# A change to a kernel

A Trainium2 kernel in raw Bass. Each change is traced through the code before it is run; then its result is given, and at the end why.

## The inputs

From the reference program:

~~~python
kernel_name = 'mk_dlrm_tower_d1_rec_r8_4f7285'
~~~

The reference program's inputs, by name, type and shape:

~~~text
r_dense_features: float32 [2048, 128]
ids: int32 [2048, 26]
tbl_0: float32 [1250, 128]
tbl_1: float32 [125000, 128]
tbl_2: float32 [1250, 128]
tbl_3: float32 [1000, 128]
tbl_4: float32 [1250, 128]
tbl_5: float32 [1000, 128]
tbl_6: float32 [1250, 128]
tbl_7: float32 [1250, 128]
tbl_8: float32 [1250, 128]
tbl_9: float32 [1250, 128]
tbl_10: float32 [1000, 128]
tbl_11: float32 [1250, 128]
tbl_12: float32 [1000, 128]
tbl_13: float32 [12500, 128]
tbl_14: float32 [1250, 128]
tbl_15: float32 [1000, 128]
tbl_16: float32 [1000, 128]
tbl_17: float32 [1250, 128]
tbl_18: float32 [1000, 128]
tbl_19: float32 [12500, 128]
tbl_20: float32 [12500, 128]
tbl_21: float32 [1250, 128]
tbl_22: float32 [1250, 128]
tbl_23: float32 [12500, 128]
tbl_24: float32 [12500, 128]
tbl_25: float32 [12500, 128]
W_top1: float32 [607, 512]
b_top1: float32 [512]
W_top2: float32 [512, 256]
b_top2: float32 [256]
W_top3: float32 [256, 1]
~~~

## The kernel

This version passes the check below.

~~~python
import concourse.bass as bass
from concourse import mybir
from contextlib import ExitStack
P = 128
QUAD = 32
def dlrm_tower_kernel(nc, dense, ids, tables, W1, b1, W2, b2, W3, y):
    fp32 = mybir.dt.float32
    ALU = mybir.AluOpType
    ACT = mybir.ActivationFunctionType
    B, D = dense.shape
    F = len(tables)
    N = F + 1
    H1, H2 = W2.shape
    TILES = B // P
    PAIR_ROWS = N * (N - 1) // 2
    GROUP = 4
    GROUPS = -(-N // GROUP)
    LANES = P // QUAD
    MQ = -(-(N - 1) // LANES)
    UNITS = 4
    UG = P // LANES // UNITS
    BANK = 512
    GB = BANK // P
    HC1, HC2 = H1 // P, H2 // P
    def columns(q):
        return min(MQ, N - 1 - MQ * q)
    def rows_of_chunk(mm):
        return QUAD * sum(mm < columns(q) for q in range(LANES))
    def pair_row(n, m):
        return D + n * (2 * N - n - 1) // 2 + (m - n - 1)
    def group_size(k):
        return min(GROUP, N - GROUP * k)
    pair_runs = []
    for n in range(N - 1):
        for q in range(LANES):
            lo = max(0, n - MQ * q)
            if lo < columns(q):
                pair_runs.append((n, lo, columns(q), q))
    ctx = ExitStack()
    with ctx:
        def sb(name, shape, dt=fp32):
            return ctx.enter_context(nc.sbuf_tensor(name, shape, dt))
        def pb(name, shape):
            return ctx.enter_context(nc.psum_tensor(name, shape, fp32))
        def sem(name):
            return ctx.enter_context(nc.semaphore(name))
        idx = sb("idx", [P, 2, F], mybir.dt.int32)
        ident = sb("ident", [P, P])
        w_dense = sb("w_dense", [D, H1])
        w_dense2 = sb("w_dense2", [D, H1])
        w_pair = sb("w_pair", [P, MQ, H1])
        w2_sb = sb("w2_sb", [P, HC1, H2])
        w3_sb = sb("w3_sb", [P, HC2])
        b1_sb = sb("b1_sb", [P, HC1])
        b2_sb = sb("b2_sb", [P, HC2])
        emb = sb("emb", [P, 2, N, D])
        featT = sb("featT", [D, 2, P, QUAD])
        denseT = sb("denseT", [D, 2, P])
        pairs = sb("pairs", [P, 2, MQ, P])
        h1 = sb("h1", [P, 2, HC1, P])
        h2 = sb("h2", [P, 2, HC2, P])
        y_sb = sb("y_sb", [P, TILES])
        ps_t = pb("ps_t", [P, 2, GROUP, P])
        ps_g = pb("ps_g", [P, 2, UG, P])
        ps_m = pb("ps_m", [P, 2, BANK])
        s_wd, s_wp, s_w2 = (sem(n) for n in ("s_wd", "s_wp", "s_w2"))
        s_gather = [[sem(f"s_gather{b}_{k}") for k in range(GROUPS)] for b in range(2)]
        s_idx = [sem(f"s_idx{b}") for b in range(2)]
        s_dense = [sem(f"s_dense{b}") for b in range(2)]
        s_open = sem("s_open")
        s_out = sem("s_out")
        s_ident0, s_ident, s_zero, s_zero_feat, s_wsum = (
            sem(n) for n in ("s_ident0", "s_ident", "s_zero", "s_zero_feat", "s_wsum"))
        s_tr, s_gram, s_p1, s_p2, s_py = (sem(n) for n in ("s_tr", "s_gram", "s_p1", "s_p2", "s_py"))
        s_tr_v, s_tr_a, s_dt = sem("s_tr_v"), sem("s_tr_a"), sem("s_dt")
        s_gram_v, s_gram_a = sem("s_gram_v"), sem("s_gram_a")
        s_h1_v, s_h1_a, s_h2_v, s_h2_a, s_y = (
            sem(n) for n in ("s_h1_v", "s_h1_a", "s_h2_v", "s_h2_a", "s_y"))
        block = ctx.enter_context(nc.Block())
        dense_t = dense.rearrange("(p t) d -> t p d", t=TILES)
        ids_t = ids.rearrange("(p t) f -> t p f", t=TILES)
        def unit_move(b, u, j, q):
            c = columns(q)
            m0 = (N - 1) * j + MQ * q
            s0 = u * UG * LANES + j
            return (pairs[QUAD * q:QUAD * (q + 1), b, 0:c, s0:s0 + LANES * (UG - 1) + 1:LANES]
                    .rearrange("p m g -> p g m"),
                    ps_g[QUAD * j:QUAD * (j + 1), u % 2, :, m0:m0 + c])
        def both_tiles(eng, tile):
            for b in range(2):
                tile(0, b, True)
            with eng.Fori(1, TILES // 2) as i:
                for b in range(2):
                    tile(i, b, False)
        @block.sync
        def _(sp):
            def load_tile(i, b):
                sp.dma_start(idx[:, b, :], ids_t[2 * i + b]).then_inc(s_idx[b], 16)
                sp.dma_start(emb[:, b, 0, :], dense_t[2 * i + b]).then_inc(s_dense[b], 16)
            for b in range(2):
                load_tile(0, b)
            sp.dma_start(w_dense[:], W1[0:D, :]).then_inc(s_wd, 16)
            sp.dma_start(w_dense2[:], W1[D + PAIR_ROWS:D + PAIR_ROWS + D, :]).then_inc(s_wd, 16)
            sp.dma_start(w2_sb[:], W2.rearrange("(c p) n -> p c n", p=P)).then_inc(s_w2, 16)
            with nc.allow_non_contiguous_dma(reason="bias and last-layer vectors, 4 bytes a partition"):
                sp.dma_start(b1_sb[:], b1.rearrange("(c p) -> p c", p=P)).then_inc(s_w2, 16)
                sp.dma_start(b2_sb[:], b2.rearrange("(c p) -> p c", p=P)).then_inc(s_w2, 16)
                sp.dma_start(w3_sb[:], W3.rearrange("(c p) o -> p (c o)", p=P)).then_inc(s_w2, 16)
            sp.wait_ge(s_zero, 1)
            for n, lo, hi, q in pair_runs:
                r = pair_row(n, 1 + MQ * q + lo)
                part = QUAD * q + n
                sp.dma_start(w_pair[part:part + 1, lo:hi, :],
                             W1[r:r + hi - lo, :].rearrange("(a r) h -> a r h", a=1)).then_inc(s_wp, 16)
            with sp.Fori(1, TILES // 2) as i:
                for b in range(2):
                    sp.wait_ge(s_tr, (2 * i + b - 1) * GROUPS)
                    load_tile(i, b)
            sp.wait_ge(s_y, TILES)
            sp.dma_start(y.rearrange("(p t) o -> p (t o)", t=TILES), y_sb[:]).then_inc(s_out, 16)
            sp.wait_ge(s_out, 16)
        @block.gpsimd
        def _(pool):
            def tile(i, b, first):
                t = 2 * i + b
                pool.wait_ge(s_idx[b], 16 * (i + 1))
                pool.sem_inc(s_open, 1)
                for k in range(GROUPS):
                    for n in range(max(1, GROUP * k), GROUP * k + group_size(k)):
                        pool.indirect_dma_start(
                            emb[:, b, n, :], None, tables[n - 1][:, :],
                            bass.IndirectOffsetOnAxis(ap=idx[:, b, n - 1:n], axis=0),
                        ).then_inc(s_gather[b][k], 16)
            pool.wait_ge(s_ident0, 1)
            pool.affine_select(out=ident[:], in_=ident[:], compare_op=ALU.not_equal, fill=1.0, base=0,
                               pattern=[[-1, P]], channel_multiplier=1).then_inc(s_ident, 1)
            both_tiles(pool, tile)
        @block.vector
        def _(dve):
            nc.vector.memset(w_pair[:], 0.0).then_inc(s_zero, 1)
            nc.vector.memset(featT[:, :, :, N:QUAD], 0.0).then_inc(s_zero_feat, 1)
            nc.vector.memset(ident[:], 0.0).then_inc(s_ident0, 1)
            dve.wait_ge(s_wd, 32)
            nc.vector.tensor_tensor(w_dense[:], w_dense[:], w_dense2[:], ALU.add).then_inc(s_wsum, 1)
            dve.wait_ge(s_w2, 64)
            def tile(i, b, first):
                t = 2 * i + b
                for k in range(GROUPS):
                    if (GROUPS * b + k) % 2 == 0:
                        if not first:
                            dve.wait_ge(s_p1, HC1 * (t - 1))
                        dve.wait_ge(s_tr, t * GROUPS + k + 1)
                        if k == 0:
                            nc.vector.tensor_copy(denseT[:, b, :], ps_t[:, GROUPS * b % 2, 0, :]).then_inc(s_dt, 1)
                        g = group_size(k)
                        nc.vector.tensor_copy(
                            featT[:, b, :, GROUP * k:GROUP * k + g].rearrange("p s f -> p f s"),
                            ps_t[:, (GROUPS * b + k) % 2, 0:g, :]).then_inc(s_tr_v, 1)
                for u in range(UNITS):
                    dve.wait_ge(s_gram, t * UNITS + u + 1)
                    for j in (0, 1):
                        for q in range(LANES):
                            nc.vector.tensor_copy(*unit_move(b, u, j, q)).then_inc(s_gram_v, 1)
                for c in range(1, HC1, 2):
                    dve.wait_ge(s_p1, HC1 * t + c + 1)
                    if not first:
                        dve.wait_ge(s_p2, HC2 * (t - 1))
                    nc.vector.tensor_scalar(h1[:, b, c, :], ps_m[:, 1, 0:P], b1_sb[:, c:c + 1], 0.0,
                                            ALU.add, ALU.max).then_inc(s_h1_v, 1)
                dve.wait_ge(s_p2, HC2 * t + 2)
                nc.vector.tensor_scalar(h2[:, b, 1, :], ps_m[:, 1, 0:P], b2_sb[:, 1:2], 0.0,
                                        ALU.add, ALU.max).then_inc(s_h2_v, 1)
            both_tiles(dve, tile)
        @block.scalar
        def _(act):
            act.wait_ge(s_w2, 64)
            def tile(i, b, first):
                t = 2 * i + b
                for k in range(GROUPS):
                    if (GROUPS * b + k) % 2 == 1:
                        if not first:
                            act.wait_ge(s_p1, HC1 * (t - 1))
                        act.wait_ge(s_tr, t * GROUPS + k + 1)
                        if k == 0:
                            nc.scalar.copy(denseT[:, b, :], ps_t[:, GROUPS * b % 2, 0, :]).then_inc(s_dt, 1)
                        g = group_size(k)
                        nc.scalar.copy(
                            featT[:, b, :, GROUP * k:GROUP * k + g].rearrange("p s f -> p f s"),
                            ps_t[:, (GROUPS * b + k) % 2, 0:g, :]).then_inc(s_tr_a, 1)
                for u in range(UNITS):
                    act.wait_ge(s_gram, t * UNITS + u + 1)
                    for j in (2, 3):
                        for q in range(LANES):
                            nc.scalar.copy(*unit_move(b, u, j, q)).then_inc(s_gram_a, 1)
                for c in range(0, HC1, 2):
                    act.wait_ge(s_p1, HC1 * t + c + 1)
                    if not first:
                        act.wait_ge(s_p2, HC2 * (t - 1))
                    nc.scalar.activation(h1[:, b, c, :], ps_m[:, 0, 0:P], ACT.Relu,
                                         bias=b1_sb[:, c:c + 1]).then_inc(s_h1_a, 1)
                act.wait_ge(s_p2, HC2 * t + 1)
                nc.scalar.activation(h2[:, b, 0, :], ps_m[:, 0, 0:P], ACT.Relu,
                                     bias=b2_sb[:, 0:1]).then_inc(s_h2_a, 1)
                act.wait_ge(s_py, t + 1)
                nc.scalar.copy(y_sb[:, bass.ds(t, 1)], ps_m[:, 0, 0:1]).then_inc(s_y, 1)
            both_tiles(act, tile)
        @block.tensor
        def _(pe):
            pe.wait_ge(s_ident, 1)
            def transposes(i, b, first):
                t = 2 * i + b
                for k in range(GROUPS):
                    kk = GROUPS * b + k
                    if kk >= 2 or not first:
                        pe.wait_ge(s_tr_v if kk % 2 == 0 else s_tr_a, i * GROUPS + kk // 2)
                    if k == 2:
                        pe.wait_ge(s_dt, t + 1)
                    landed = group_size(k) - (k == 0)
                    if k == 0:
                        pe.wait_ge(s_dense[b], 16 * (i + 1))
                    pe.wait_ge(s_gather[b][k], 16 * landed * (i + 1))
                    for x in range(group_size(k)):
                        last = nc.tensor.transpose(ps_t[:, kk % 2, x, :], emb[:, b, GROUP * k + x, :], ident[:])
                    last.then_inc(s_tr, 1)
            def tile(i, b, first):
                t = 2 * i + b
                transposes(i, b, first)
                pe.wait_ge(s_tr_v, i * GROUPS + (GROUPS * b + GROUPS + 1) // 2)
                pe.wait_ge(s_tr_a, i * GROUPS + (GROUPS * b + GROUPS) // 2)
                for u in range(UNITS):
                    if u >= 2 or not (first and b == 0):
                        pe.wait_ge(s_gram_v, (t * UNITS + u - 1) * 2 * LANES)
                        pe.wait_ge(s_gram_a, (t * UNITS + u - 1) * 2 * LANES)
                    for g in range(UG):
                        s0 = (u * UG + g) * LANES
                        last = nc.tensor.matmul(ps_g[:, u % 2, g, 0:LANES * (N - 1)],
                                                featT[:, b, s0:s0 + LANES, :],
                                                featT[:, b, s0:s0 + LANES, 1:N], start=True, stop=True)
                    last.then_inc(s_gram, 1)
                if first and b == 0:
                    pe.wait_ge(s_wsum, 1)
                    pe.wait_ge(s_wp, 16 * len(pair_runs))
                    pe.wait_ge(s_w2, 64)
                pe.wait_ge(s_dt, t + 1)
                pe.wait_ge(s_gram_v, (t + 1) * UNITS * 2 * LANES)
                pe.wait_ge(s_gram_a, (t + 1) * UNITS * 2 * LANES)
                for c in range(HC1):
                    if c >= 2:
                        pe.wait_ge(s_h1_v if c % 2 else s_h1_a, HC1 // 2 * t + c // 2)
                    elif not (first and b == 0):
                        pe.wait_ge(s_h2_v if c % 2 else s_y, t)
                    cols = slice(c * P, (c + 1) * P)
                    nc.tensor.matmul(ps_m[:, c % 2, 0:P], w_dense[:, cols], denseT[:, b, :], start=True, stop=False)
                    for mm in range(MQ):
                        rows = rows_of_chunk(mm)
                        last = nc.tensor.matmul(ps_m[:, c % 2, 0:P], w_pair[0:rows, mm, cols], pairs[0:rows, b, mm, :],
                                                start=False, stop=(mm == MQ - 1))
                    last.then_inc(s_p1, 1)
                pe.wait_ge(s_h1_a, HC1 // 2 * (t + 1))
                pe.wait_ge(s_h1_v, HC1 // 2 * (t + 1))
                for c2 in range(HC2):
                    for c in range(HC1):
                        last = nc.tensor.matmul(ps_m[:, c2, 0:P], w2_sb[:, c, c2 * P:(c2 + 1) * P], h1[:, b, c, :],
                                                start=(c == 0), stop=(c == HC1 - 1))
                    last.then_inc(s_p2, 1)
                pe.wait_ge(s_h2_a, t + 1)
                pe.wait_ge(s_h2_v, t + 1)
                for c2 in range(HC2):
                    last = nc.tensor.matmul(ps_m[:, 0, 0:1], h2[:, b, c2, :], w3_sb[:, c2:c2 + 1],
                                            start=(c2 == 0), stop=(c2 == HC2 - 1))
                last.then_inc(s_py, 1)
            both_tiles(pe, tile)
_F = 26
_INS = (['r_dense_features', 'ids'] + [f'tbl_{f}' for f in range(_F)]
        + ['W_top1', 'b_top1', 'W_top2', 'b_top2', 'W_top3'])
def kernel(**inputs):
    import numpy as _np
    import concourse.bacc as _bacc
    from concourse import mybir as _mybir
    from concourse.bass_utils import run_bass_kernel_spmd as _run
    nc = _bacc.Bacc("TRN2", target_bir_lowering=False, num_devices=1)
    arrays, args = {}, []
    for name in _INS:
        a = _np.ascontiguousarray(inputs[name])
        arrays[f"in_{name}_dram"] = a
        args.append(nc.dram_tensor(f"in_{name}_dram", a.shape, _mybir.dt.from_np(a.dtype), kind="ExternalInput").ap())
    batch = inputs['r_dense_features'].shape[0]
    out = nc.dram_tensor("out_0_dram", (batch, 1), _mybir.dt.float32, kind="ExternalOutput").ap()
    dlrm_tower_kernel(nc, args[0], args[1], args[2:2 + _F], *args[2 + _F:], out)
    r = _run(nc, [arrays], core_ids=[0])
    return r.results[0]["out_0_dram"]
~~~

## The check

Each version is built for the chip and then run in the instruction-level simulator with its race detector on. The run must end, and the outputs must be finite and agree with the reference within bounds. A version can fail by a data race, a semaphore race, a deadlock, NaN or inf, wrong values, a read of memory that it has not written, or a refusal by the build. The simulator fills memory that was never written with NaN and refuses most reads of bytes that still belong to an earlier tile.

## Change 1, to the kernel above

~~~diff
--- before.py
+++ after.py
@@ -4,7 +4,7 @@
 P = 128
 QUAD = 32
 def dlrm_tower_kernel(nc, dense, ids, tables, W1, b1, W2, b2, W3, y):
-    fp32 = mybir.dt.float32
+    fp32, fp32r, fp16, i32 = mybir.dt.float32, mybir.dt.float32r, mybir.dt.float16, mybir.dt.int32
     ALU = mybir.AluOpType
     ACT = mybir.ActivationFunctionType
     B, D = dense.shape
@@ -12,30 +12,57 @@
     N = F + 1
     H1, H2 = W2.shape
     TILES = B // P
+    PAIRS = TILES // 2
     PAIR_ROWS = N * (N - 1) // 2
-    GROUP = 4
-    GROUPS = -(-N // GROUP)
     LANES = P // QUAD
     MQ = -(-(N - 1) // LANES)
     UNITS = 4
     UG = P // LANES // UNITS
     BANK = 512
-    GB = BANK // P
     HC1, HC2 = H1 // P, H2 // P
+    LOOKUP = (13, 16, 19, 4, 6, 11, 17)
+    GROUPS = ((0, 1, 2, 3), (7, 8, 9, 10), (20, 21, 22, 23), (24, 25, 26, 5), (12, 15, 18, 14))
+    NG, GROUP, NL = len(GROUPS), len(GROUPS[0]), len(LOOKUP)
+    assert sorted(LOOKUP + sum(GROUPS, ())) == list(range(N)) and GROUPS[0][0] == 0
+    ROWS = tables[LOOKUP[0] - 1].shape[0]
+    assert all(tables[n - 1].shape[0] == ROWS for n in LOOKUP)
+    LC = -(-ROWS // P)
+    LP = ROWS // LC
+    assert LP * LC == ROWS
+    JOBS = [tuple(range(x, min(x + 2, NL))) for x in range(0, NL, 2)]
+    NJ = len(JOBS)
+    OHB = 4
+    def runs(features):
+        out, a = [], 0
+        while a < len(features):
+            e = a + 1
+            step = features[e] - features[a] if e < len(features) else 1
+            while e < len(features) and step > 0 and features[e] - features[e - 1] == step:
+                e += 1
+            out.append((a, features[a], features[e - 1] + 1, step if e > a + 1 else 1, e - a))
+            a = e
+        return out
     def columns(q):
         return min(MQ, N - 1 - MQ * q)
     def rows_of_chunk(mm):
         return QUAD * sum(mm < columns(q) for q in range(LANES))
     def pair_row(n, m):
         return D + n * (2 * N - n - 1) // 2 + (m - n - 1)
-    def group_size(k):
-        return min(GROUP, N - GROUP * k)
     pair_runs = []
     for n in range(N - 1):
         for q in range(LANES):
             lo = max(0, n - MQ * q)
             if lo < columns(q):
                 pair_runs.append((n, lo, columns(q), q))
+    def uses_of(jobs):
+        first = [("T", 0, k) for k in range(NG)]
+        second = [("T", 1, k) for k in range(NG)]
+        if not jobs:
+            return first + second
+        return first + [("J", 0)] + second + [("J", g) for g in range(1, NJ)]
+    PRO = [("J", g) for g in range(NJ)]
+    STEADY = len(uses_of(True))
+    assert len(PRO) % 2 == 0 and STEADY % 2 == 0
     ctx = ExitStack()
     with ctx:
         def sb(name, shape, dt=fp32):
@@ -44,8 +71,8 @@
             return ctx.enter_context(nc.psum_tensor(name, shape, fp32))
         def sem(name):
             return ctx.enter_context(nc.semaphore(name))
-        idx = sb("idx", [P, 2, F], mybir.dt.int32)
         ident = sb("ident", [P, P])
+        ident16 = sb("ident16", [P, P], fp16)
         w_dense = sb("w_dense", [D, H1])
         w_dense2 = sb("w_dense2", [D, H1])
         w_pair = sb("w_pair", [P, MQ, H1])
@@ -53,223 +80,447 @@
         w3_sb = sb("w3_sb", [P, HC2])
         b1_sb = sb("b1_sb", [P, HC1])
         b2_sb = sb("b2_sb", [P, HC2])
-        emb = sb("emb", [P, 2, N, D])
+        stage = sb("stage", [LP, 3, LC * D])
+        tab_h = sb("tab_h", [LP, NL, LC, D])
+        tab_l = sb("tab_l", [LP, NL, LC, D])
+        row_i = sb("row_i", [LP, LC], i32)
+        row = sb("row", [LP, LC])
+        ids_all = sb("ids_all", [P, TILES, F], i32)
+        ids16 = sb("ids16", [P, NL, TILES], fp16)
+        onehot = sb("onehot", [LP, OHB, LC, 2 * P])
+        stash = sb("stash", [D, NL, 2 * P])
+        idx = sb("idx", [P, 2, F], i32)
+        emb = sb("emb", [P, 2, NG, GROUP, D])
         featT = sb("featT", [D, 2, P, QUAD])
         denseT = sb("denseT", [D, 2, P])
-        pairs = sb("pairs", [P, 2, MQ, P])
-        h1 = sb("h1", [P, 2, HC1, P])
-        h2 = sb("h2", [P, 2, HC2, P])
+        pairs = sb("pairs", [P, MQ, P])
+        h1 = sb("h1", [P, HC1, P])
+        h2 = sb("h2", [P, HC2, P])
         y_sb = sb("y_sb", [P, TILES])
-        ps_t = pb("ps_t", [P, 2, GROUP, P])
+        ps_t = pb("ps_t", [P, 2, BANK])
         ps_g = pb("ps_g", [P, 2, UG, P])
-        ps_m = pb("ps_m", [P, 2, BANK])
-        s_wd, s_wp, s_w2 = (sem(n) for n in ("s_wd", "s_wp", "s_w2"))
-        s_gather = [[sem(f"s_gather{b}_{k}") for k in range(GROUPS)] for b in range(2)]
+        ps_m = pb("ps_m", [P, BANK])
+        ps_id = pb("ps_id", [P, 2, 2 * P])
+        s_wd, s_wp, s_w2, s_ids = sem("s_wd"), sem("s_wp"), sem("s_w2"), sem("s_ids")
+        s_stage = [sem(f"s_stage{x}") for x in range(3)]
+        s_gather = [[sem(f"s_gather{b}_{k}") for k in range(NG)] for b in range(2)]
         s_idx = [sem(f"s_idx{b}") for b in range(2)]
         s_dense = [sem(f"s_dense{b}") for b in range(2)]
         s_open = sem("s_open")
         s_out = sem("s_out")
-        s_ident0, s_ident, s_zero, s_zero_feat, s_wsum = (
-            sem(n) for n in ("s_ident0", "s_ident", "s_zero", "s_zero_feat", "s_wsum"))
+        s_zero, s_zero_feat, s_ident0, s_ident, s_ident16, s_row0, s_row, s_ids16, s_wsum = (
+            sem(n) for n in ("s_zero", "s_zero_feat", "s_ident0", "s_ident", "s_ident16", "s_row0", "s_row",
+                             "s_ids16", "s_wsum"))
+        s_tab_h, s_tab_l = sem("s_tab_h"), sem("s_tab_l")
         s_tr, s_gram, s_p1, s_p2, s_py = (sem(n) for n in ("s_tr", "s_gram", "s_p1", "s_p2", "s_py"))
-        s_tr_v, s_tr_a, s_dt = sem("s_tr_v"), sem("s_tr_a"), sem("s_dt")
+        s_id, s_looked = sem("s_id"), sem("s_looked")
+        s_use_v, s_use_a, s_dt = sem("s_use_v"), sem("s_use_a"), sem("s_dt")
+        s_onehot, s_placed = sem("s_onehot"), sem("s_placed")
         s_gram_v, s_gram_a = sem("s_gram_v"), sem("s_gram_a")
-        s_h1_v, s_h1_a, s_h2_v, s_h2_a, s_y = (
-            sem(n) for n in ("s_h1_v", "s_h1_a", "s_h2_v", "s_h2_a", "s_y"))
+        s_h1, s_h2, s_y = sem("s_h1"), sem("s_h2"), sem("s_y")
         block = ctx.enter_context(nc.Block())
         dense_t = dense.rearrange("(p t) d -> t p d", t=TILES)
         ids_t = ids.rearrange("(p t) f -> t p f", t=TILES)
-        def unit_move(b, u, j, q):
+        def unit_move(u, j, q):
             c = columns(q)
             m0 = (N - 1) * j + MQ * q
             s0 = u * UG * LANES + j
-            return (pairs[QUAD * q:QUAD * (q + 1), b, 0:c, s0:s0 + LANES * (UG - 1) + 1:LANES]
+            return (pairs[QUAD * q:QUAD * (q + 1), 0:c, s0:s0 + LANES * (UG - 1) + 1:LANES]
                     .rearrange("p m g -> p g m"),
                     ps_g[QUAD * j:QUAD * (j + 1), u % 2, :, m0:m0 + c])
-        def both_tiles(eng, tile):
-            for b in range(2):
-                tile(0, b, True)
-            with eng.Fori(1, TILES // 2) as i:
-                for b in range(2):
-                    tile(i, b, False)
+        def group_moves(bank, b, k):
+            return [(featT[:, b, :, f0:end:step].rearrange("p s f -> p f s"),
+                     ps_t[:, bank, a * P:(a + n) * P].rearrange("p (f s) -> p f s", s=P))
+                    for a, f0, end, step, n in runs(GROUPS[k])]
+        def stash_moves(b):
+            return [(featT[:, b, :, f0:end:step].rearrange("p s f -> p f s"),
+                     stash[:, a:a + n, b * P:(b + 1) * P])
+                    for a, f0, end, step, n in runs(LOOKUP)]
+        def job_move(bank, g):
+            n = len(JOBS[g])
+            return (stash[:, JOBS[g][0]:JOBS[g][0] + n, :].rearrange("p x s -> p (x s)"),
+                    ps_t[:, bank, 0:n * 2 * P])
+        def all_pairs(eng, pair):
+            pair(0, True, True)
+            with eng.Fori(1, PAIRS - 1) as i:
+                pair(i, False, True)
+            pair(PAIRS - 1, False, False)
+        def place(use, i, jobs):
+            p = uses_of(jobs).index(use)
+            return p % 2, len(PRO) // 2 + STEADY // 2 * i + p // 2
+        def transposed(i, b, k):
+            return (2 * i + b) * NG + k + 1
+        def looked_up(g, r):
+            return NL * r + JOBS[g][-1] + 1
         @block.sync
         def _(sp):
             def load_tile(i, b):
                 sp.dma_start(idx[:, b, :], ids_t[2 * i + b]).then_inc(s_idx[b], 16)
-                sp.dma_start(emb[:, b, 0, :], dense_t[2 * i + b]).then_inc(s_dense[b], 16)
-            for b in range(2):
-                load_tile(0, b)
+                sp.dma_start(emb[:, b, 0, 0, :], dense_t[2 * i + b]).then_inc(s_dense[b], 16)
+            def load_table(x):
+                if x >= 3:
+                    sp.wait_ge(s_tab_h, x - 2)
+                    sp.wait_ge(s_tab_l, x - 2)
+                sp.dma_start(stage[:, x % 3, :],
+                             tables[LOOKUP[x] - 1].rearrange("(p c) d -> p (c d)", c=LC)).then_inc(s_stage[x % 3], 16)
+            load_tile(0, 0)
+            sp.dma_start(ids_all[:], ids.rearrange("(p t) f -> p t f", t=TILES)).then_inc(s_ids, 16)
+            load_table(0)
+            load_table(1)
+            load_tile(0, 1)
+            load_table(2)
             sp.dma_start(w_dense[:], W1[0:D, :]).then_inc(s_wd, 16)
             sp.dma_start(w_dense2[:], W1[D + PAIR_ROWS:D + PAIR_ROWS + D, :]).then_inc(s_wd, 16)
+            sp.wait_ge(s_zero, 1)
+            share = -(-len(pair_runs) // (NL - 3))
+            for z, (n, lo, hi, q) in enumerate(pair_runs):
+                r = pair_row(n, 1 + MQ * q + lo)
+                part = QUAD * q + n
+                sp.dma_start(w_pair[part:part + 1, lo:hi, :],
+                             W1[r:r + hi - lo, :].rearrange("(a r) h -> a r h", a=1)).then_inc(s_wp, 16)
+                if z % share == share // 2:
+                    load_table(3 + z // share)
             sp.dma_start(w2_sb[:], W2.rearrange("(c p) n -> p c n", p=P)).then_inc(s_w2, 16)
             with nc.allow_non_contiguous_dma(reason="bias and last-layer vectors, 4 bytes a partition"):
                 sp.dma_start(b1_sb[:], b1.rearrange("(c p) -> p c", p=P)).then_inc(s_w2, 16)
                 sp.dma_start(b2_sb[:], b2.rearrange("(c p) -> p c", p=P)).then_inc(s_w2, 16)
                 sp.dma_start(w3_sb[:], W3.rearrange("(c p) o -> p (c o)", p=P)).then_inc(s_w2, 16)
-            sp.wait_ge(s_zero, 1)
-            for n, lo, hi, q in pair_runs:
-                r = pair_row(n, 1 + MQ * q + lo)
-                part = QUAD * q + n
-                sp.dma_start(w_pair[part:part + 1, lo:hi, :],
-                             W1[r:r + hi - lo, :].rearrange("(a r) h -> a r h", a=1)).then_inc(s_wp, 16)
-            with sp.Fori(1, TILES // 2) as i:
+            def pair(i, jobs):
                 for b in range(2):
-                    sp.wait_ge(s_tr, (2 * i + b - 1) * GROUPS)
+                    sp.wait_ge(s_tr, transposed(i - 1, b, NG - 1))
                     load_tile(i, b)
+            with sp.Fori(1, PAIRS) as i:
+                pair(i, True)
             sp.wait_ge(s_y, TILES)
             sp.dma_start(y.rearrange("(p t) o -> p (t o)", t=TILES), y_sb[:]).then_inc(s_out, 16)
             sp.wait_ge(s_out, 16)
         @block.gpsimd
         def _(pool):
-            def tile(i, b, first):
-                t = 2 * i + b
-                pool.wait_ge(s_idx[b], 16 * (i + 1))
-                pool.sem_inc(s_open, 1)
-                for k in range(GROUPS):
-                    for n in range(max(1, GROUP * k), GROUP * k + group_size(k)):
-                        pool.indirect_dma_start(
-                            emb[:, b, n, :], None, tables[n - 1][:, :],
-                            bass.IndirectOffsetOnAxis(ap=idx[:, b, n - 1:n], axis=0),
-                        ).then_inc(s_gather[b][k], 16)
+            pool.memset(ident[:], 0.0).then_inc(s_ident0, 1)
             pool.wait_ge(s_ident0, 1)
             pool.affine_select(out=ident[:], in_=ident[:], compare_op=ALU.not_equal, fill=1.0, base=0,
                                pattern=[[-1, P]], channel_multiplier=1).then_inc(s_ident, 1)
-            both_tiles(pool, tile)
+            pool.iota(row_i[:], pattern=[[1, LC]], base=0, channel_multiplier=LC).then_inc(s_row0, 1)
+            pool.memset(w_pair[:], 0.0).then_inc(s_zero, 1)
+            def tile(i, b):
+                pool.wait_ge(s_idx[b], 16 * (i + 1))
+                pool.sem_inc(s_open, 1)
+                for k in range(NG):
+                    for x, n in enumerate(GROUPS[k]):
+                        if n:
+                            pool.indirect_dma_start(
+                                emb[:, b, k, x, :], None, tables[n - 1][:, :],
+                                bass.IndirectOffsetOnAxis(ap=idx[:, b, n - 1:n], axis=0),
+                            ).then_inc(s_gather[b][k], 16)
+            for b in range(2):
+                tile(0, b)
+            with pool.Fori(1, PAIRS) as i:
+                for b in range(2):
+                    tile(i, b)
         @block.vector
         def _(dve):
-            nc.vector.memset(w_pair[:], 0.0).then_inc(s_zero, 1)
             nc.vector.memset(featT[:, :, :, N:QUAD], 0.0).then_inc(s_zero_feat, 1)
-            nc.vector.memset(ident[:], 0.0).then_inc(s_ident0, 1)
-            dve.wait_ge(s_wd, 32)
-            nc.vector.tensor_tensor(w_dense[:], w_dense[:], w_dense2[:], ALU.add).then_inc(s_wsum, 1)
-            dve.wait_ge(s_w2, 64)
-            def tile(i, b, first):
+            dve.wait_ge(s_row0, 1)
+            nc.vector.tensor_copy(row[:], row_i[:]).then_inc(s_row, 1)
+            dve.wait_ge(s_ident, 1)
+            nc.vector.tensor_copy(ident16[:], ident[:]).then_inc(s_ident16, 1)
+            dve.wait_ge(s_ids, 16)
+            for x, n in enumerate(LOOKUP):
+                nc.vector.tensor_copy(ids16[:, x, :], ids_all[:, :, n - 1]).then_inc(s_ids16, 1)
+            dve.wait_ge(s_row, 1)
+            def one_hots(x, r):
+                dve.wait_ge(s_id, NJ * r + x // 2 + 1)
+                before = NL * r + x - OHB + 1 if x >= OHB else NL * (r - 1) + (x + OHB if x + OHB < NL else x) + 1
+                if x >= OHB or not (isinstance(r, int) and r == 0):
+                    dve.wait_ge(s_looked, before)
+                for c in range(LC):
+                    last = nc.vector.tensor_scalar(onehot[:, x % OHB, c, :].bitcast(fp32r), ps_id[0:LP, x % 2, :],
+                                                   row[:, c:c + 1], None, ALU.is_equal)
+                last.then_inc(s_onehot, 1)
+            def evacuate(use, i, jobs):
+                bank, _ = place(use, i, jobs)
+                if bank:
+                    return
+                if use[0] == "J":
+                    dve.wait_ge(s_looked, looked_up(use[1], i + 1))
+                    dve.wait_ge(s_placed, 2 * (i + 1))
+                    nc.vector.tensor_copy(*job_move(0, use[1])).then_inc(s_use_v, 1)
+                    return
+                _, b, k = use
+                dve.wait_ge(s_tr, transposed(i, b, k))
+                if k == 0:
+                    nc.vector.tensor_copy(denseT[:, b, :], ps_t[:, 0, 0:P]).then_inc(s_dt, 1)
+                for move in group_moves(0, b, k):
+                    last = nc.vector.tensor_copy(*move)
+                last.then_inc(s_use_v, 1)
+            def gram(i, b, units):
                 t = 2 * i + b
-                for k in range(GROUPS):
-                    if (GROUPS * b + k) % 2 == 0:
-                        if not first:
-                            dve.wait_ge(s_p1, HC1 * (t - 1))
-                        dve.wait_ge(s_tr, t * GROUPS + k + 1)
-                        if k == 0:
-                            nc.vector.tensor_copy(denseT[:, b, :], ps_t[:, GROUPS * b % 2, 0, :]).then_inc(s_dt, 1)
-                        g = group_size(k)
-                        nc.vector.tensor_copy(
-                            featT[:, b, :, GROUP * k:GROUP * k + g].rearrange("p s f -> p f s"),
-                            ps_t[:, (GROUPS * b + k) % 2, 0:g, :]).then_inc(s_tr_v, 1)
-                for u in range(UNITS):
+                for u in units:
                     dve.wait_ge(s_gram, t * UNITS + u + 1)
                     for j in (0, 1):
                         for q in range(LANES):
-                            nc.vector.tensor_copy(*unit_move(b, u, j, q)).then_inc(s_gram_v, 1)
-                for c in range(1, HC1, 2):
-                    dve.wait_ge(s_p1, HC1 * t + c + 1)
-                    if not first:
-                        dve.wait_ge(s_p2, HC2 * (t - 1))
-                    nc.vector.tensor_scalar(h1[:, b, c, :], ps_m[:, 1, 0:P], b1_sb[:, c:c + 1], 0.0,
-                                            ALU.add, ALU.max).then_inc(s_h1_v, 1)
-                dve.wait_ge(s_p2, HC2 * t + 2)
-                nc.vector.tensor_scalar(h2[:, b, 1, :], ps_m[:, 1, 0:P], b2_sb[:, 1:2], 0.0,
-                                        ALU.add, ALU.max).then_inc(s_h2_v, 1)
-            both_tiles(dve, tile)
+                            last = nc.vector.tensor_copy(*unit_move(u, j, q))
+                    last.then_inc(s_gram_v, 1)
+            for g in range(NJ):
+                for x in JOBS[g]:
+                    one_hots(x, 0)
+                for x in JOBS[g]:
+                    dve.wait_ge(s_stage[x % 3], 16 * (x // 3 + 1))
+                    dve.wait_ge(s_tab_h, x + 1)
+                    nc.vector.tensor_tensor(tab_l[:, x].rearrange("p c d -> p (c d)").bitcast(fp32r), stage[:, x % 3, :],
+                                            tab_h[:, x].rearrange("p c d -> p (c d)"), ALU.subtract).then_inc(s_tab_l, 1)
+                if g % 2:
+                    dve.wait_ge(s_looked, looked_up(g - 1, 0))
+                    nc.vector.tensor_copy(*job_move(0, g - 1)).then_inc(s_use_v, 1)
+            dve.wait_ge(s_wd, 32)
+            nc.vector.tensor_tensor(w_dense[:], w_dense[:], w_dense2[:], ALU.add).then_inc(s_wsum, 1)
+            def pair(i, first, jobs):
+                if jobs:
+                    one_hots(0, i + 1)
+                    one_hots(1, i + 1)
+                for k in range(NG):
+                    evacuate(("T", 0, k), i, jobs)
+                if jobs:
+                    one_hots(2, i + 1)
+                    one_hots(3, i + 1)
+                    evacuate(("J", 0), i, jobs)
+                gram(i, 0, range(UNITS))
+                if jobs:
+                    one_hots(4, i + 1)
+                    one_hots(5, i + 1)
+                for k in range(NG):
+                    evacuate(("T", 1, k), i, jobs)
+                if jobs:
+                    evacuate(("J", 1), i, jobs)
+                    one_hots(6, i + 1)
+                gram(i, 1, (0, 1))
+                if jobs:
+                    evacuate(("J", 2), i, jobs)
+                gram(i, 1, (2, 3))
+                if jobs:
+                    evacuate(("J", 3), i, jobs)
+            all_pairs(dve, pair)
         @block.scalar
         def _(act):
+            for x in range(NL):
+                act.wait_ge(s_stage[x % 3], 16 * (x // 3 + 1))
+                nc.scalar.copy(tab_h[:, x].rearrange("p c d -> p (c d)").bitcast(fp32r),
+                               stage[:, x % 3, :]).then_inc(s_tab_h, 1)
+                if x % 4 == 3:
+                    g = x // 2
+                    act.wait_ge(s_looked, looked_up(g, 0))
+                    nc.scalar.copy(*job_move(1, g)).then_inc(s_use_a, 1)
+            if NL % 4 != 0:
+                act.wait_ge(s_looked, looked_up(NJ - 1, 0))
+                nc.scalar.copy(*job_move(1, NJ - 1)).then_inc(s_use_a, 1)
             act.wait_ge(s_w2, 64)
-            def tile(i, b, first):
+            def evacuate(use, i, jobs):
+                bank, _ = place(use, i, jobs)
+                if not bank:
+                    return
+                if use[0] == "J":
+                    act.wait_ge(s_looked, looked_up(use[1], i + 1))
+                    act.wait_ge(s_placed, 2 * (i + 1))
+                    nc.scalar.copy(*job_move(1, use[1])).then_inc(s_use_a, 1)
+                    return
+                _, b, k = use
+                act.wait_ge(s_tr, transposed(i, b, k))
+                if k == 0:
+                    nc.scalar.copy(denseT[:, b, :], ps_t[:, 1, 0:P]).then_inc(s_dt, 1)
+                for move in group_moves(1, b, k):
+                    last = nc.scalar.copy(*move)
+                last.then_inc(s_use_a, 1)
+            def gram(i, b, units):
                 t = 2 * i + b
-                for k in range(GROUPS):
-                    if (GROUPS * b + k) % 2 == 1:
-                        if not first:
-                            act.wait_ge(s_p1, HC1 * (t - 1))
-                        act.wait_ge(s_tr, t * GROUPS + k + 1)
-                        if k == 0:
-                            nc.scalar.copy(denseT[:, b, :], ps_t[:, GROUPS * b % 2, 0, :]).then_inc(s_dt, 1)
-                        g = group_size(k)
-                        nc.scalar.copy(
-                            featT[:, b, :, GROUP * k:GROUP * k + g].rearrange("p s f -> p f s"),
-                            ps_t[:, (GROUPS * b + k) % 2, 0:g, :]).then_inc(s_tr_a, 1)
-                for u in range(UNITS):
+                for u in units:
                     act.wait_ge(s_gram, t * UNITS + u + 1)
                     for j in (2, 3):
                         for q in range(LANES):
-                            nc.scalar.copy(*unit_move(b, u, j, q)).then_inc(s_gram_a, 1)
-                for c in range(0, HC1, 2):
-                    act.wait_ge(s_p1, HC1 * t + c + 1)
-                    if not first:
-                        act.wait_ge(s_p2, HC2 * (t - 1))
-                    nc.scalar.activation(h1[:, b, c, :], ps_m[:, 0, 0:P], ACT.Relu,
-                                         bias=b1_sb[:, c:c + 1]).then_inc(s_h1_a, 1)
-                act.wait_ge(s_p2, HC2 * t + 1)
-                nc.scalar.activation(h2[:, b, 0, :], ps_m[:, 0, 0:P], ACT.Relu,
-                                     bias=b2_sb[:, 0:1]).then_inc(s_h2_a, 1)
+                            last = nc.scalar.copy(*unit_move(u, j, q))
+                    last.then_inc(s_gram_a, 1)
+            def relu1(t):
+                act.wait_ge(s_p1, t + 1)
+                for c in range(HC1):
+                    last = nc.scalar.activation(h1[:, c, :], ps_m[:, c * P:(c + 1) * P], ACT.Relu,
+                                                bias=b1_sb[:, c:c + 1])
+                last.then_inc(s_h1, 1)
+            def relu2(t):
+                act.wait_ge(s_p2, t + 1)
+                for c in range(HC2):
+                    last = nc.scalar.activation(h2[:, c, :], ps_m[:, c * P:(c + 1) * P], ACT.Relu,
+                                                bias=b2_sb[:, c:c + 1])
+                last.then_inc(s_h2, 1)
+            def take_y(t):
                 act.wait_ge(s_py, t + 1)
-                nc.scalar.copy(y_sb[:, bass.ds(t, 1)], ps_m[:, 0, 0:1]).then_inc(s_y, 1)
-            both_tiles(act, tile)
+                nc.scalar.copy(y_sb[:, bass.ds(t, 1)], ps_m[:, HC2 * P:HC2 * P + 1]).then_inc(s_y, 1)
+            def pair(i, first, jobs):
+                act.wait_ge(s_use_v, len(PRO) // 2 + STEADY // 2 * i)
+                if not first:
+                    act.wait_ge(s_gram, 2 * i * UNITS)
+                for b in range(2):
+                    for move in stash_moves(b):
+                        last = nc.scalar.copy(*move)
+                    last.then_inc(s_placed, 1)
+                if not first:
+                    relu1(2 * i - 1)
+                for k in range(NG):
+                    evacuate(("T", 0, k), i, jobs)
+                if not first:
+                    relu2(2 * i - 1)
+                if jobs:
+                    evacuate(("J", 0), i, jobs)
+                if not first:
+                    take_y(2 * i - 1)
+                gram(i, 0, range(UNITS))
+                relu1(2 * i)
+                for k in range(NG):
+                    evacuate(("T", 1, k), i, jobs)
+                relu2(2 * i)
+                if jobs:
+                    evacuate(("J", 1), i, jobs)
+                take_y(2 * i)
+                gram(i, 1, (0, 1))
+                if jobs:
+                    evacuate(("J", 2), i, jobs)
+                gram(i, 1, (2, 3))
+                if jobs:
+                    evacuate(("J", 3), i, jobs)
+            all_pairs(act, pair)
+            relu1(TILES - 1)
+            relu2(TILES - 1)
+            take_y(TILES - 1)
         @block.tensor
         def _(pe):
-            pe.wait_ge(s_ident, 1)
-            def transposes(i, b, first):
-                t = 2 * i + b
-                for k in range(GROUPS):
-                    kk = GROUPS * b + k
-                    if kk >= 2 or not first:
-                        pe.wait_ge(s_tr_v if kk % 2 == 0 else s_tr_a, i * GROUPS + kk // 2)
-                    if k == 2:
-                        pe.wait_ge(s_dt, t + 1)
-                    landed = group_size(k) - (k == 0)
+            pe.wait_ge(s_ident16, 1)
+            pe.wait_ge(s_ids16, NL)
+            def spread_ids(g, r):
+                if g >= 1 or not (isinstance(r, int) and r == 0):
+                    pe.wait_ge(s_onehot, NL * r + JOBS[g][0])
+                for x in JOBS[g]:
+                    for b in range(2):
+                        last = nc.tensor.matmul(ps_id[:, x % 2, b * P:(b + 1) * P],
+                                                ids16[:, x, bass.ds(2 * r + b, 1)].to_broadcast([P, P]),
+                                                ident16[:], start=True, stop=True)
+                last.then_inc(s_id, 1)
+            def lookup(g, r, bank, freed):
+                if not (isinstance(freed, int) and freed == 0):
+                    pe.wait_ge(s_use_a if bank else s_use_v, freed)
+                for x in JOBS[g]:
+                    if isinstance(r, int) and r == 0:
+                        pe.wait_ge(s_tab_h, x + 1)
+                        pe.wait_ge(s_tab_l, x + 1)
+                    pe.wait_ge(s_onehot, NL * r + x + 1)
+                    out = ps_t[:, bank, x % 2 * 2 * P:(x % 2 + 1) * 2 * P]
+                    for c in range(LC):
+                        for part in (tab_h, tab_l):
+                            last = nc.tensor.matmul(out, part[:, x, c, :].bitcast(fp32r),
+                                                    onehot[:, x % OHB, c, :].bitcast(fp32r),
+                                                    start=(c == 0 and part is tab_h),
+                                                    stop=(c == LC - 1 and part is tab_l))
+                    last.then_inc(s_looked, 1)
+            def job(g, i):
+                bank, freed = place(("J", g), i, True)
+                lookup(g, i + 1, bank, freed)
+            def transposes(i, b, jobs):
+                for k in range(NG):
+                    bank, freed = place(("T", b, k), i, jobs)
+                    pe.wait_ge(s_use_a if bank else s_use_v, freed)
                     if k == 0:
                         pe.wait_ge(s_dense[b], 16 * (i + 1))
-                    pe.wait_ge(s_gather[b][k], 16 * landed * (i + 1))
-                    for x in range(group_size(k)):
-                        last = nc.tensor.transpose(ps_t[:, kk % 2, x, :], emb[:, b, GROUP * k + x, :], ident[:])
+                    pe.wait_ge(s_gather[b][k], 16 * (GROUP - (k == 0)) * (i + 1))
+                    for x in range(GROUP):
+                        last = nc.tensor.transpose(ps_t[:, bank, x * P:(x + 1) * P], emb[:, b, k, x, :], ident[:])
                     last.then_inc(s_tr, 1)
-            def tile(i, b, first):
+            def gram(i, b, units, jobs):
                 t = 2 * i + b
-                transposes(i, b, first)
-                pe.wait_ge(s_tr_v, i * GROUPS + (GROUPS * b + GROUPS + 1) // 2)
-                pe.wait_ge(s_tr_a, i * GROUPS + (GROUPS * b + GROUPS) // 2)
-                for u in range(UNITS):
-                    if u >= 2 or not (first and b == 0):
-                        pe.wait_ge(s_gram_v, (t * UNITS + u - 1) * 2 * LANES)
-                        pe.wait_ge(s_gram_a, (t * UNITS + u - 1) * 2 * LANES)
+                if units[0] == 0:
+                    for k in (NG - 2, NG - 1):
+                        bank, freed = place(("T", b, k), i, jobs)
+                        pe.wait_ge(s_use_a if bank else s_use_v, freed + 1)
+                    pe.wait_ge(s_placed, t + 1)
+                    if isinstance(t, int) and t == 0:
+                        pe.wait_ge(s_zero_feat, 1)
+                for u in units:
+                    if not isinstance(t, int) or t * UNITS + u >= 2:
+                        pe.wait_ge(s_gram_v, t * UNITS + u - 1)
+                        pe.wait_ge(s_gram_a, t * UNITS + u - 1)
                     for g in range(UG):
                         s0 = (u * UG + g) * LANES
                         last = nc.tensor.matmul(ps_g[:, u % 2, g, 0:LANES * (N - 1)],
                                                 featT[:, b, s0:s0 + LANES, :],
                                                 featT[:, b, s0:s0 + LANES, 1:N], start=True, stop=True)
                     last.then_inc(s_gram, 1)
-                if first and b == 0:
+            def layer1(t, b):
+                if isinstance(t, int) and t == 0:
                     pe.wait_ge(s_wsum, 1)
                     pe.wait_ge(s_wp, 16 * len(pair_runs))
                     pe.wait_ge(s_w2, 64)
+                else:
+                    pe.wait_ge(s_y, t)
                 pe.wait_ge(s_dt, t + 1)
-                pe.wait_ge(s_gram_v, (t + 1) * UNITS * 2 * LANES)
-                pe.wait_ge(s_gram_a, (t + 1) * UNITS * 2 * LANES)
+                pe.wait_ge(s_gram_v, (t + 1) * UNITS)
+                pe.wait_ge(s_gram_a, (t + 1) * UNITS)
                 for c in range(HC1):
-                    if c >= 2:
-                        pe.wait_ge(s_h1_v if c % 2 else s_h1_a, HC1 // 2 * t + c // 2)
-                    elif not (first and b == 0):
-                        pe.wait_ge(s_h2_v if c % 2 else s_y, t)
                     cols = slice(c * P, (c + 1) * P)
-                    nc.tensor.matmul(ps_m[:, c % 2, 0:P], w_dense[:, cols], denseT[:, b, :], start=True, stop=False)
+                    nc.tensor.matmul(ps_m[:, cols], w_dense[:, cols], denseT[:, b, :], start=True, stop=False)
                     for mm in range(MQ):
                         rows = rows_of_chunk(mm)
-                        last = nc.tensor.matmul(ps_m[:, c % 2, 0:P], w_pair[0:rows, mm, cols], pairs[0:rows, b, mm, :],
+                        last = nc.tensor.matmul(ps_m[:, cols], w_pair[0:rows, mm, cols], pairs[0:rows, mm, :],
                                                 start=False, stop=(mm == MQ - 1))
-                    last.then_inc(s_p1, 1)
-                pe.wait_ge(s_h1_a, HC1 // 2 * (t + 1))
-                pe.wait_ge(s_h1_v, HC1 // 2 * (t + 1))
+                last.then_inc(s_p1, 1)
+            def layer2(t):
+                pe.wait_ge(s_h1, t + 1)
                 for c2 in range(HC2):
                     for c in range(HC1):
-                        last = nc.tensor.matmul(ps_m[:, c2, 0:P], w2_sb[:, c, c2 * P:(c2 + 1) * P], h1[:, b, c, :],
-                                                start=(c == 0), stop=(c == HC1 - 1))
-                    last.then_inc(s_p2, 1)
-                pe.wait_ge(s_h2_a, t + 1)
-                pe.wait_ge(s_h2_v, t + 1)
+                        last = nc.tensor.matmul(ps_m[:, c2 * P:(c2 + 1) * P], w2_sb[:, c, c2 * P:(c2 + 1) * P],
+                                                h1[:, c, :], start=(c == 0), stop=(c == HC1 - 1))
+                last.then_inc(s_p2, 1)
+            def layer3(t):
+                pe.wait_ge(s_h2, t + 1)
                 for c2 in range(HC2):
-                    last = nc.tensor.matmul(ps_m[:, 0, 0:1], h2[:, b, c2, :], w3_sb[:, c2:c2 + 1],
+                    last = nc.tensor.matmul(ps_m[:, HC2 * P:HC2 * P + 1], h2[:, c2, :], w3_sb[:, c2:c2 + 1],
                                             start=(c2 == 0), stop=(c2 == HC2 - 1))
                 last.then_inc(s_py, 1)
-            both_tiles(pe, tile)
+            spread_ids(0, 0)
+            for g in range(NJ):
+                if g + 1 < NJ:
+                    spread_ids(g + 1, 0)
+                lookup(g, 0, g % 2, g // 2)
+            def pair(i, first, jobs):
+                if jobs:
+                    spread_ids(0, i + 1)
+                if not first:
+                    layer1(2 * i - 1, 1)
+                transposes(i, 0, jobs)
+                if jobs:
+                    spread_ids(1, i + 1)
+                if not first:
+                    layer2(2 * i - 1)
+                if jobs:
+                    job(0, i)
+                if not first:
+                    layer3(2 * i - 1)
+                gram(i, 0, range(UNITS), jobs)
+                if jobs:
+                    spread_ids(2, i + 1)
+                layer1(2 * i, 0)
+                transposes(i, 1, jobs)
+                if jobs:
+                    spread_ids(3, i + 1)
+                layer2(2 * i)
+                if jobs:
+                    job(1, i)
+                layer3(2 * i)
+                gram(i, 1, (0, 1), jobs)
+                if jobs:
+                    job(2, i)
+                gram(i, 1, (2, 3), jobs)
+                if jobs:
+                    job(3, i)
+            all_pairs(pe, pair)
+            layer1(TILES - 1, 1)
+            layer2(TILES - 1)
+            layer3(TILES - 1)
 _F = 26
 _INS = (['r_dense_features', 'ids'] + [f'tbl_{f}' for f in range(_F)]
         + ['W_top1', 'b_top1', 'W_top2', 'b_top2', 'W_top3'])
~~~

### Trace

1. Hunks in order.
- Dtypes, `PAIRS`, `LOOKUP` (7 features), `GROUPS` (5 of 4), `LC`/`LP`, `JOBS` = (0,1),(2,3),(4,5),(6), `runs`, `uses_of`.
- Buffers: new `stage`, `tab_h`, `tab_l`, `row`, `ids_all`, `ids16`, `onehot`, `stash`, `ident16`. `pairs`, `h1`, `h2` become single.
- PSUM: `ps_t` two banks shared by transposes and lookups, `ps_m` one bank, new `ps_id`.
- Semaphores: `s_use_v/a`, `s_id`, `s_looked`, `s_onehot`, `s_placed`, tables, ids.
- Sync: table loads are interleaved with the 4-byte and pair rows. Pool: memset, iota, gathers by group.
- Vector: one-hots, low table parts, bank 0 evacuations, half the gram moves.
- Scalar: high parts, bank 1 evacuations, stash placement, all relus, y.
- Tensor: id spreading, fp32r lookups, software-pipelined layers.

2. Does PSUM fit? `ps_t` takes 2 banks, `ps_g` 2*8*128*4 bytes = 4 banks, `ps_m` 1, `ps_id` 2*256*4 = 2048 bytes = 1. The sum is 8. SBUF depends on `ROWS`; that total is left open.

3. Are the index helpers right? `runs(LOOKUP)` gives (13,16,19), (4,6), (11,17), with stash positions 0-2, 3-4, 5-6. `runs` of (12,15,18,14) gives 12:19:3 and then 14. `pair_runs` has 7+14+21+26 = 68 entries, `share` = 17, so tables 3 to 6 load at z = 8, 25, 42, 59. All seven are loaded.

4. Is `ps_id` shared safely? Both halves lie in one bank. `spread_ids(g, r)` waits `pe.wait_ge(s_onehot, NL * r + JOBS[g][0])`, so every earlier one-hot has been read. The vector engine reads only after `s_id`, incremented by the group's last matmul. No overlap of a write with a read remains.

5. One-hot slots: for x=4, r=0, `before` = 1, the lookup of x=0. For x=0 at r=1, slot 0 was last used by x=4, `before` = 5, which counts x=0..4. For x=3, slot 3 was last used by 3 itself, `before` = 4. For x=6, `before` = 7r+3. Each slot is free before it is rewritten.

6. Does the prologue run? PE issues spread0, spread1, lookup0, spread2, lookup1, spread3, lookup2, lookup3. spread1 needs 2 one-hots and lookup0 needs `s_tab_l` 2; both come in the vector engine's g=0 round. Its `job_move(0, 0)` waits `s_looked` 2. Scalar stops after x=3 for `s_looked` 4, met by lookup1. lookup2 waits `s_use_v` 1 and lookup3 waits `s_use_a` 1. Stage slot 0 is reloaded after `s_tab_h` 1 and `s_tab_l` 1. There is no cycle.

7. Uses of `ps_t` in a steady pair: T0 at positions 0-4, J0 at 5 (bank 1), T1 at 6-10, J1 at 11 (bank 1), J2 at 12 (bank 0), J3 at 13 (bank 1). `freed` = 2 + 7i + p//2, seven increments per bank per pair. The last pair has T1 at 5-9 on both sides of the handshake, so `s_dt` of the last tile comes from scalar; PE's `layer1(2i, 0)` has already waited for the previous value, which orders the two incrementers.

8. Does a steady pair deadlock? One-hots 0 and 1 follow spread0; spread1 needs them; job0 needs them and bank 1. Scalar does T0, relu2, J0, take_y, matching PE's layer2, job0, layer3. One-hots 4 and 5 need spread2 and job0, both issued before. One-hot 6 needs spread3 and x=2 of job1, which come before gram(i,1). job3 then finds its one-hot. It runs through.

9. Single `pairs`: gram(i,0) on PE follows layer1(2i-1), and the moves wait `s_gram`; matmuls complete in order, as the Trainium skill states in its TensorE page, so the old reads are over. `h1` is rewritten after `s_p1` of the next tile, after layer2 of this one. `ps_m` is rewritten by layer1 after `s_y` t; its four groups are sequential, so each start's clearing of bits harms no open group. `denseT` and `emb` close likewise through PE order and `s_tr`.

10. Operand legality: fp32r matmul inputs are written through `.bitcast(fp32r)` outputs; the ids matmul has fp16 on both sides with fp32 output. `row` gives p*LC+c, the same as `"(p c) d -> p (c d)"`. High and low parts add back to the table value. Nothing here refuses or gives wrong values.

11. `featT`: placement waits `act.wait_ge(s_gram, 2 * i * UNITS)`, so old grams have finished; PE waits `s_placed` t+1 and, at t=0, `s_zero_feat`.

12. Who writes `stash` before `stash_moves` reads it? Vector's writes are covered: `act.wait_ge(s_use_v, len(PRO) // 2 + STEADY // 2 * i)`. Scalar writes the rest: J1 and J3 in the prologue, J0, J1, J3 in a steady pair. These increment `s_use_a`, and scalar never waits on `s_use_a` anywhere.

13. Is scalar's own write covered another way? Prologue J1 is: lookup3 waits `s_use_a` 1, and scalar then waits `s_looked` 7. Prologue J3 is not: `nc.scalar.copy(*job_move(1, NJ - 1)).then_inc(s_use_a, 1)` writes stash[6], then come waits on `s_w2` and `s_use_v` 2, whose signals do not depend on that copy. The third placement copy reads stash[5:7]. At a middle trip, J3 ends the pair; the next pair waits `s_use_v` and `s_gram` 8i. The last gram units were issued before job3, so neither follows that copy.

14. Does queue order suffice on one engine? The Trainium skill calls ScalarE's queue strict FIFO, which is issue order. Its VectorE page reports same-engine read-after-write going stale without a semaphore, with a ScalarE accumulator case too, and that one intervening op removed it on VectorE; here two copies intervene. The code itself treats such pairs as needing a wait: `dve.wait_ge(s_row, 1)` has no other consumer of `s_row`, and scalar waits on its own `s_placed` before rewriting `stash`. The read after scalar's own stash write is the one dependency without such a wait.

15. Weighing: handshakes, slots, PSUM and arithmetic close. The remaining place is scalar's write of stash[6] read by scalar with no semaphore between, in the prologue and in each pair. It would first be met at pair 0 as a data race. The doubt is whether the detector accepts ScalarE's in-order execution as an order. The forecast leans to a race.

Verdict before the run: it fails with a data race (chance of passing: 40 in 100).

### Result

The version failed with a data race.

~~~text
RaceCondition: Single-core race (core 0)
READ(stash) without proper synchronization with prior op WRITE(stash) which is Activation instruction #9, but this READ is only synchronized with Activation instructions through #8.
Prior Instruction I-1069 : ACT TensorCopy wait:S[s_looked]>=7 out=[dt.float32@stash_set+1536:[[1792, 128], [1, 256]]] in=[dt.float32@ps_t_set+512:[[1024, 128], [1, 256]]]  update:S[s_use_a]++1
Current Instruction I-1074 : ACT TensorCopy out=[dt.float32@featT_set+11:[[8192, 128], [6, 2], [32, 128]]] in=[dt.float32@stash_set+1280:[[1792, 128], [256, 2], [1, 128]]]  update:S[s_placed]++1
~~~

## Trying a fix

Step 13 found this fault: I-1069, waiting `s_looked` at 7, is prologue J3 writing `stash[6]`; I-1074 is the third placement copy, reading from offset 1280. Only Activation #8 is covered, not #9. Before each placement, scalar needs its own `s_use_a` count, `2 + 7 * i`, beside `s_use_v`.

~~~diff
--- before.py
+++ after.py
@@ -356,4 +356,5 @@
             def pair(i, first, jobs):
                 act.wait_ge(s_use_v, len(PRO) // 2 + STEADY // 2 * i)
+                act.wait_ge(s_use_a, len(PRO) // 2 + STEADY // 2 * i)
                 if not first:
                     act.wait_ge(s_gram, 2 * i * UNITS)
~~~

The prologue gives `s_use_a` two increments, and each steady pair adds seven, at odd positions 1 to 13, so the new count is reached exactly by scalar's earlier copies. It covers J3 in the prologue and at every trip, and later increments follow the wait, so neither a deadlock nor a semaphore race should arise. The first race stopped the run early, so a hidden fault in the loop or in the fp32r values remains the main risk. Chance of passing: 77 in 100.

The patched version passed the check.

The run confirms that the count is reachable and leaves no second fault under the check; the patched version was not run on a chip. The patch cures the fault by waiting for completion. It gives up the overlap of J3 with the first two placement copies, which do not read `stash[6]`. The wait could stand before the copy of `stash[5:7]` instead. The prologue and loop gaps were not tested apart.

## Why change 1 failed

The rule comes from the message: queue order on one engine does not order a read after that engine's write. Before the change scalar read no SBUF buffer that it had written; the tensor engine or the output DMA read them, behind waits on scalar's counts.

Chip harm is unclear: the Trainium skill gives ScalarE a strict FIFO queue, yet reports stale same-engine reads on trn2; one intervening op removed that on VectorE, and here two copies intervene.

The trace in hindsight. The forecast before the first run was right, and steps 12 to 14 decided it.

Step 1 is false in "table loads are interleaved with the 4-byte and pair rows": of those two, only the pair rows hold `load_table` (tables 3 to 6; tables 0 to 2 are loaded earlier), and the bias and last-layer loads follow that loop.

Step 9's "four groups" rests on `H1`, and step 10's "Nothing here refuses or gives wrong values" on `ROWS` and fp32r precision.

The failing result settles step 15's doubt about the detector: it does not accept in-order issue on the scalar engine as an order. The patched version removes the doubt about the build, space and values under the check.

To carry over. When a change makes an engine read a buffer that it has itself written, check that a chain of waits leads from the completion of each such write to the read, or that an explicit drain of that engine stands between them. A wait on the engine's own count is one way. A wait on another engine's count serves only where that count follows the write, as the wait for `s_looked` at 7 does for prologue J1.
